# A change to a kernel

A Trainium2 kernel in Tile. Each change is traced through the code before it is run; then its result is given, and at the end why.

## The inputs

The reference program's inputs, by name, type and shape:

~~~text
L0_attn_a_x: float32 [4, 256, 256]
L0_attn_a_W_in: float32 [9248, 256]
L0_attn_a_conv_w: float32 [512, 1, 4]
L0_attn_a_conv_b: float32 [512]
L0_attn_a_A_log: float32 [32]
L0_attn_a_D_param: float32 [512]
L0_attn_a_dt_bias: float32 [32]
L0_attn_a_W_out: float32 [256, 512]
L0_attn_b_Wq: float32 [2048, 256]
L0_attn_b_Wk: float32 [2048, 256]
L0_attn_b_Wv: float32 [4096, 256]
L0_attn_b_Wo: float32 [256, 4096]
L0_attn_b_Wq_conv: float32 [2048, 128, 4]
L0_attn_b_bq_conv: float32 [2048]
L0_attn_b_Wk_conv: float32 [2048, 128, 4]
L0_attn_b_bk_conv: float32 [2048]
L0_attn_b_Wg: float32 [16, 256]
L0_attn_b_bg: float32 [16]
L0_attn_b_Wb: float32 [16, 256]
L0_attn_b_bb: float32 [16]
L0_ffn_gate_w: float32 [16, 256]
L0_ffn_sgate_w: float32 [1, 256]
L0_ffn_w13: float32 [16, 352, 256]
L0_ffn_w2: float32 [16, 256, 176]
L0_ffn_shared_gate_up_w: float32 [1408, 256]
L0_ffn_shared_down_w: float32 [256, 704]
~~~

## The kernel

This version passes the check below. Parts that the changes do not touch are left out, as marked.

~~~python
from contextlib import ExitStack, contextmanager
import concourse.bass as bass
import concourse.tile as tile
from concourse import mybir
from concourse._compat import with_exitstack
from concourse.ap import dram_disjoint_views
from concourse.masks import make_identity
F32 = mybir.dt.float32
FR = mybir.dt.float32r
BF = mybir.dt.bfloat16
I32 = mybir.dt.int32
AF = mybir.ActivationFunctionType
ALU = mybir.AluOpType
AX = mybir.AxisListType
P = 128
NB, SEQ, DM = 4, 256, 256
T = NB * SEQ
NT = T // P
KC = DM // P
MH, MHD, DI = 32, 16, 512
AH, VE = 16, 256
NE, TOPK, EI, SI = 16, 4, 176, 704
EH = EI // 2
NSH = (SI + P - 1) // P
SREST = SI % P
NSLOT = T * TOPK // P + NE - 1
EARLY = 2
SURE = T * TOPK // P + 4
NS2 = NSLOT + NSLOT % 2
HS = SEQ // 2
MASKED = -1.0e30
NO_SYNC = mybir.DependencyInfo(mybir.DependencyClass.NoSync, mybir.DependencyReason.DATA)
PE, ACT, DVE, POOL = (
# ... lines 34 to 39 left out
def stack_kernel(
# ... lines 41 to 57 left out
    a_bbg,
    a_wo,
    f_w13,
    f_w2,
# ... lines 62 to 64 left out
):
    nc = tc.nc
    const = ctx.enter_context(tc.tile_pool(name="const", bufs=1))
    resid = ctx.enter_context(tc.tile_pool(name="resid", bufs=1))
    small = ctx.enter_context(tc.tile_pool(name="small", bufs=1))
    wpool = ctx.enter_context(tc.tile_pool(name="wpool", bufs=3))
    dram = ctx.enter_context(tc.tile_pool(name="dram", bufs=1, space=bass.MemoryType.DRAM))
    psw = ctx.enter_context(tc.tile_pool(name="psw", bufs=4, space=bass.MemoryType.PSUM))
    psacc = ctx.enter_context(tc.tile_pool(name="psacc", bufs=1, space=bass.MemoryType.PSUM))
    def first(fn):
        def run(*args):
            with tc.high_priority(400):
                return fn(*args)
        return run
    @contextmanager
    def behind(*before):
        with ExitStack() as held:
            for ins in before:
                held.enter_context(tc.issue_after(ins))
            yield
    @contextmanager
    def in_order(*engines):
        traced = nc.cur_bb.bb.instructions
        last = traced[-1]
        yield
        start = next(k for k in reversed(range(len(traced))) if traced[k] is last) + 1
        before = {}
        for ins in traced[start:]:
            if ins.engine in engines:
                if ins.engine in before:
                    tc.add_manual_dep(ins, before[ins.engine].name, NO_SYNC, reason="in_order")
                before[ins.engine] = ins
    def bank(name):
        return psw.tile([P, 512], F32, tag="bank", name=name)
    def acc_bank(j, name):
        return psacc.tile([P, 512], F32, tag=f"acc{j}", name=f"{name}_{j}")
    x = resid.tile([P, NT, DM], F32, tag="x", name="x")
# ... lines 102 to 104 left out
    ident = const.tile([P, P], F32, tag="ident", name="ident")
    make_identity(nc, ident)
    upto = const.tile([P, P], F32, tag="upto", name="upto")
# ... lines 108 to 111 left out
    after = const.tile([P, P], F32, tag="after", name="after")
# ... lines 113 to 116 left out
    lit = const.tile([P, 1], F32, tag="lit", name="lit")
    nc.gpsimd.memset(lit, 0.0)
    fpool = rpool = None
    before = const.tile([P, P], BF, tag="before", name="before")
# ... lines 121 to 124 left out
    ones = const.tile([P, P], BF, tag="ones", name="ones")
    nc.gpsimd.memset(ones, 1.0)
    def counted(name, n, step, base, lane_step):
        ci = small.tile([P, n], I32, tag="counted", name=f"{name}_i", bufs=1)
        nc.gpsimd.iota(ci, pattern=[[step, n]], base=base, channel_multiplier=lane_step)
        c = const.tile([P, n], F32, tag=name, name=name)
        nc.vector.tensor_copy(c, ci)
        return c
# ... lines 133 to 135 left out
    convw = const.tile([P, DI // P, 4], F32, tag="convw", name="convw")
    nc.gpsimd.dma_start(convw, m_convw)
    convb = const.tile([P, DI // P], F32, tag="convb", name="convb")
    nc.gpsimd.dma_start(convb, m_convb)
    dpar = const.tile([P, DI // P], F32, tag="dpar", name="dpar")
    nc.gpsimd.dma_start(dpar, m_d)
    dtb = const.tile([P, MH], F32, tag="dtb", name="dtb")
    nc.gpsimd.dma_start(dtb, m_dtb.partition_broadcast(P))
    alog = const.tile([P, MH], F32, tag="alog", name="alog")
    nc.gpsimd.dma_start(alog, m_alog.partition_broadcast(P))
    bbg = const.tile([P, 2 * AH], F32, tag="bbg", name="bbg")
    nc.gpsimd.dma_start(bbg, a_bbg.partition_broadcast(P))
    bconv = const.tile([P, 2, AH], F32, tag="bconv", name="bconv")
    nc.gpsimd.dma_start(bconv, a_bconv)
    def halves(hi, lo, src, hi_eng, lo_eng):
        a = (hi_eng.copy if hi_eng is nc.scalar else hi_eng.tensor_copy)(hi, src)
        return a.ins, lo_eng.tensor_sub(lo, src, hi).ins
    def pair(pool, shape, tag, name, bufs=None):
        kw = {} if bufs is None else {"bufs": bufs}
        return (
            pool.tile(shape, FR, tag=f"{tag}_h", name=f"{name}_h", **kw),
            pool.tile(shape, FR, tag=f"{tag}_l", name=f"{name}_l", **kw),
        )
    def load_split(shape, src, tag, name, hi_eng, lo_eng, bufs=3, sbufs=2, pool=wpool):
        st = pool.tile(shape, F32, tag=f"{tag}_s", name=f"{name}_s", bufs=sbufs)
        nc.sync.dma_start(st, src)
        w = pair(pool, shape, tag, name, bufs)
        halves(w[0], w[1], st, hi_eng, lo_eng)
        return w
    in_turn = False
    def pinned(ins):
        if in_turn:
            tc.keep_in_program_order(ins)
    def matmul(*args, **kw):
        pinned(nc.tensor.matmul(*args, **kw))
    def transpose(*args):
        pinned(nc.tensor.transpose(*args))
    def mm3(ps, a, b, start, stop, **kw):
        matmul(ps, a[0], b[0], start=start, stop=False, **kw)
        matmul(ps, a[0], b[1], start=False, stop=False, **kw)
        matmul(ps, a[1], b[0], start=False, stop=stop, **kw)
    def at(w, *idx):
        return (w[0][idx], w[1][idx])
    def small_w(src, n, name):
        return load_split([P, KC, n], src, f"sw{n}", name, nc.scalar, nc.vector, bufs=1, sbufs=1)
    class Normed:
        def __init__(self, tag, rows=None):
            self.tag, self.rows, self.T, self.tok = tag, rows, [None, None], [None] * NT
            self.mv = small.tile([P, NT, 2], F32, tag="ln_mv", name=f"mv_{tag}", bufs=2)
            self.rstd = small.tile([P, NT], F32, tag="ln_rstd", name=f"rstd_{tag}", bufs=2)
        @first
        def stats(self, half):
            tag, mv = self.tag, self.mv
            H = NT // 2
            s = slice(half * H, (half + 1) * H)
            for i in range(half * H, (half + 1) * H):
                st = small.tile([P, 6], F32, tag="ln_st", name=f"st_{tag}_{i}", bufs=3)
                nc.vector.bn_stats(st, x[:, i, :])
                nc.vector.bn_aggr(mv[:, i, :], st)
            with in_order(DVE):
                ve = small.tile([P, H], F32, tag="ln_ve", name=f"ve_{tag}_{half}", bufs=2)
                nc.vector.tensor_scalar_add(ve, mv[:, s, 1], 1e-5)
                sd = small.tile([P, H], F32, tag="ln_sd", name=f"sd_{tag}_{half}", bufs=2)
                nc.scalar.activation(sd, ve, AF.Sqrt)
                nc.vector.tensor_scalar_mul(ve, ve, -0.5)
                r0 = small.tile([P, H], F32, tag="ln_r0", name=f"r0_{tag}_{half}", bufs=2)
                nc.vector.reciprocal(r0, sd)
                t = small.tile([P, H], F32, tag="ln_t", name=f"t_{tag}_{half}", bufs=2)
# ... lines 204 to 206 left out
                for i in range(half * H, (half + 1) * H):
                    xn = small.tile([P, DM], F32, tag="xn", name=f"xn_{tag}_{i}", bufs=NT)
# ... lines 209 to 213 left out
                    self.tok[i] = xn
            self.last = ins.ins
        @first
        def turn(self, half):
            H = NT // 2
            xT = pair(resid, [P, KC, 512], f"xT{half}", f"xT_{self.tag}_{half}")
            for k in range(KC):
                pt = bank(f"pt_{self.tag}_{half}_{k}")
                for j in range(H):
                    transpose(pt[:, bass.ts(j, P)], self.tok[half * H + j][:, k * P : (k + 1) * P], ident)
                halves(xT[0][:, k], xT[1][:, k], pt, nc.scalar, nc.vector)
            self.T[half] = xT
    def tokens_first(v, zT, first_row, n):
        rows = slice(first_row, first_row + n)
        for i in range(v.shape[1]):
            transpose(v[:, i, :], zT[rows, bass.ts(i, P)], ident[rows, rows])
    def feature_proj(ps, xn, w, half):
        for k in range(KC):
            mm3(ps, w(k), at(xn.T[half], slice(None), k), k == 0, k == KC - 1)
    def narrow_proj(v, xn, w, n, half, name, pool, tag):
        ps = bank(name)
        feature_proj(ps, xn, lambda k: at(w, slice(None), k), half)
        zT = pool.tile([P, 512], F32, tag=tag, name=f"{name}_s")
        nc.scalar.copy(zT[:n], ps[:n, :])
        return lambda: tokens_first(v[:, half * (NT // 2) : (half + 1) * (NT // 2), :], zT, 0, n)
    def log1p_exp_neg_abs(z, n, tag):
        def t(what):
            s = small.tile([P, NT * 2 * AH], F32, tag=f"l1p_{what}", name=f"{what}_{tag}")
            return s[:, : NT * n].rearrange("p (t n) -> p t n", n=n)
# ... lines 243 to 256 left out
    def tile_sums(g, nh, tag):
        res = []
        for what, tri in (("cum", upto), ("rest", after)):
            ps = bank(f"ps_{what}_{tag}")[:, : NT * nh].rearrange("p (t h) -> p t h", h=nh)
            matmul(ps, tri, g, start=True, stop=True)
            s = small.tile([P, NT * MH], F32, tag=what, name=f"{what}_{tag}")
            s = s[:, : NT * nh].rearrange("p (h t) -> p t h", h=nh)
            nc.vector.tensor_copy(s, ps)
            res.append(s)
        return res
    @first
    def rows_to_dram(src, nh, dst, tag):
        per = P // NT
        flat = src.rearrange("p t h -> p (h t)")
        for g in range(nh // per):
            hs = bass.ts(g, per)
            ps = bank(f"ps_rt_{tag}_{g}")
            transpose(ps[:, :P], flat[:, bass.ts(g, P)], ident)
            s = small.tile([P, P], F32, tag="rt", name=f"rt_{tag}_{g}", bufs=2)
            nc.vector.tensor_copy(s, ps[:, :P])
            nc.sync.dma_start(dst[hs].rearrange("h t l -> (h t) l"), s)
# ... lines 278 to 281 left out
        def cols(c, t):
            return c.rearrange("p (b t) h -> p b t h", t=2)[:, :, t, h : h + 1].to_broadcast([P, NB, P])
# ... lines 284 to 296 left out
    def scores(sc, dec, kT, qT, tag, bs=range(NB)):
        for b in bs:
            ps = bank(f"sc_{tag}_{b}")
            first, second = bass.ds(b * SEQ, P), bass.ds(b * SEQ + P, P)
            matmul(ps[:, :SEQ], kT[:, first], qT[:, bass.ts(b, SEQ)], start=True, stop=True)
            matmul(ps[:, SEQ : SEQ + P], kT[:, second], qT[:, second], start=True, stop=True)
            nc.vector.tensor_mul(
                sc[:, b], ps[:, : SEQ + P].rearrange("p (k l) -> p k l", l=P), dec[:, b]
            )
    def add_transposed(acc, half, pool, tag):
        o = pool.tile([P, T], F32, tag="qk1", name=f"oT_{tag}_{half}", bufs=1).rearrange("p (k t) -> p k t", k=KC)
# ... lines 308 to 318 left out
    def mixer_a(xn, nxt):
        NC4 = DI // P
        with ExitStack() as lctx:
            big = lctx.enter_context(tc.tile_pool(name="a_big", bufs=1, reuse_waits="tile"))
            pro = tc.tile_pool(name="a_pro", bufs=2, reuse_waits="tile")
            work = pro.__enter__()
            valT = [big.tile([P, T], F32, tag=f"valT{c}", name=f"valT{c}") for c in range(NC4)]
            val = [big.tile([P, NT, 4, 48], F32, tag=f"val{c}", name=f"val{c}") for c in range(NC4)]
            gateT = [big.tile([P, T], F32, tag=f"gateT{c}", name=f"gateT{c}") for c in range(NC4)]
# ... lines 328 to 330 left out
            def val_gate(c, half):
                if half == 0:
                    wvg[c] = load_split([P, 2, KC, P], m_wvg[c], "w512", f"wvg_{c}", nc.scalar, nc.vector)
                    vps[c] = work.tile([P, NB, SEQ + 3], F32, tag="vp", name=f"vp_{c}")
                    nc.gpsimd.memset(vps[c][:, :, 0:3], 0.0)
                w, vp = wvg[c], vps[c]
                ps = bank(f"ps_val_{c}_{half}")
                feature_proj(ps, xn, lambda k: at(w, slice(None), 0, k), half)
                nc.scalar.copy(vp[:, 2 * half : 2 * half + 2, 3:], ps.rearrange("p (b l) -> p b l", l=SEQ))
                ps = bank(f"ps_gate_{c}_{half}")
                feature_proj(ps, xn, lambda k: at(w, slice(None), 1, k), half)
                nc.scalar.activation(gateT[c][:, bass.ts(half, 512)], ps, AF.Silu)
            def convolve(c):
                vp = vps[c]
                acc = valT[c].rearrange("p (b l) -> p b l", l=SEQ)
                nc.vector.tensor_scalar(
                    acc, vp[:, :, 0:SEQ], convw[:, c, 0:1], convb[:, c : c + 1], ALU.mult, ALU.add
                )
                for j in range(1, 4):
                    nc.vector.scalar_tensor_tensor(
                        acc, vp[:, :, j : j + SEQ], convw[:, c, j : j + 1], acc, ALU.mult, ALU.add
                    )
                nc.scalar.activation(acc, acc, AF.Silu)
            def turn_values(c):
                for half in range(2):
                    pt = bank(f"pt_val_{c}_{half}")
                    for j in range(4):
                        transpose(pt[:, bass.ts(j, P)], valT[c][:, bass.ts(4 * half + j, P)], ident)
                    pv = pt.rearrange("p (t g e d) -> p t g e d", t=4, e=2, d=MHD)
                    for e in range(2):
                        nc.vector.tensor_copy(
                            val[c][:, 4 * half : 4 * half + 4, :, 32 * e : 32 * e + MHD], pv[:, :, :, e, :]
                        )
# ... lines 364 to 366 left out
            def log_decays():
                z = small.tile([P, NT, MH], F32, tag="z_dt", name="z_dt")
                nc.vector.tensor_add(z, zdt, dtb.unsqueeze(1).to_broadcast([P, NT, MH]))
                l1p = log1p_exp_neg_abs(z, MH, "dt")
                nc.vector.scalar_tensor_tensor(z, z, 0.0, l1p, ALU.max, ALU.add)
                ea = small.tile([P, MH], F32, tag="ea", name="ea")
                nc.scalar.activation(ea, alog, AF.Exp)
                nc.vector.scalar_tensor_tensor(
                    z, z, -1.0, ea.unsqueeze(1).to_broadcast([P, NT, MH]), ALU.mult, ALU.mult
                )
                return z
            xn.stats(0)
            xn.turn(0)
            xn.stats(1)
            val_gate(0, 0)
            narrow_proj(zdt, xn, wdt, MH, 0, "ps_dt_0", work, "zT")()
            val_gate(1, 0)
            xn.turn(1)
            narrow_proj(zdt, xn, wdt, MH, 1, "ps_dt_1", work, "zT")()
            z = log_decays()
            val_gate(0, 1)
# ... lines 388 to 393 left out
            cum_d = dram.tile([MH, NT, P], F32, tag="cum_a", name="cum_a")
# ... lines 395 to 402 left out
            work = lctx.enter_context(tc.tile_pool(name="a_work", bufs=2, reuse_waits="tile"))
            def project(h):
                w = load_split([P, 2, KC, P], m_wbc[h], "w512", f"wbc_{h}", nc.scalar, nc.vector)
                dec = work.tile([P, NB, 3, P], F32, tag="dec", name=f"dec_{h}", bufs=5)
                decays(dec, cum_d, cum, rest, h)
                nc.scalar.activation(dec, dec, AF.Exp)
                bc = []
                for s in range(2):
                    t = work.tile([P, T], F32, tag=f"bc{s}", name=f"bc{s}_{h}")
# ... lines 412 to 417 left out
            def score(h, dec, bc):
                scores(dec, dec, bc[0], bc[1], f"a{h}")
                return h, dec
# ... lines 421 to 437 left out
            def drain(pend):
                nonlocal group, yps
                group.append(score(*pend))
                if len(group) == 4:
# ... lines 442 to 446 left out
                    if p == 1:
                        for half in range(2):
                            cols = bass.ts(half, 512)
                            y = gateT[c][:, cols]
                            tmp = work.tile([P, 512], F32, tag="ytmp", name=f"ytmp_{c}_{half}", bufs=1)
# ... lines 452 to 474 left out
            for n, h in enumerate(order):
# ... lines 476 to 483 left out
                if n == 20:
                    for c in range(NC4):
                        wout[c] = load_split([P, DM], m_wout[c], f"wout{c}", f"wout_{c}", nc.scalar, nc.vector, bufs=1, sbufs=1, pool=big)
                    project_out(0, [0, 1])
            drain(pend)
            project_out(0, [2, 3])
            nxt.stats(0)
            project_out(1, [0, 1, 2, 3])
            nxt.turn(0)
            nxt.stats(1)
    def route(tag, lg):
        nk = NT * TOPK
        H = NT // 2
        r = {}
        def t(name, shape, dtype=F32):
            return rpool.tile(shape, dtype, tag=name, name=f"{name}_{tag}")
# ... lines 500 to 527 left out
        def ranks():
            ps = acc_bank(1, f"ps_rank_{tag}")
            pre = ps[:, : NT * NE].rearrange("p (t e) -> p t e", e=NE)
            tot = ps[:, NT * NE : NT * NE + NE]
            matmul(pre, before, mb, start=True, stop=False, skip_group_check=True)
            for j in range(1, NT):
                matmul(
                    pre[:, j:, :], ones, mb[:, : NT - j, :], start=False, stop=j == NT - 1, skip_group_check=True
                )
            for i in range(NT):
                matmul(tot, ones, mb[:, i, :], start=False, stop=i == NT - 1, skip_group_check=True)
            r["pre"], r["tot"] = pre, tot
        @first
        def numbered():
            a, b = cnt
            nc.vector.tensor_single_scalar(a[:, :, NE:], rep[:, :, :NE], 0.0, ALU.is_lt)
            m = t("mask", [P, NT, NE])
            nc.vector.tensor_copy(m, a[:, :, NE:])
            for sh in (1, 2, 4, 8):
                nc.vector.tensor_add(b[:, :, NE:], a[:, :, NE:], a[:, :, NE - sh : 2 * NE - sh])
                a, b = b, a
            nc.vector.tensor_mul(m, m, a[:, :, NE:])
            r["cnt"] = m
# ... lines 551 to 588 left out
        def inverse(q):
            oh = rpool.tile([P, NT, P], FR, tag="oh", name=f"oh_{tag}_{q}", bufs=2)
            js = bass.ts(q, NT)
            def spread(what, n):
                return what[:, js].unsqueeze(2).to_broadcast([P, NT, n])
# ... lines 594 to 596 left out
            os = rpool.tile([P, NT, NS2], FR, tag="os", name=f"os_{tag}_{q}", bufs=2)
# ... lines 598 to 603 left out
        def inverse_sum(q):
            if q == 0:
                r["tab"] = acc_bank(2, f"ps_tab_{tag}")[:, :NS2]
            oh, os = r["inv", q]
            for j in range(NT):
                matmul(
                    r["tab"], oh[:, j], os[:, j], start=q + j == 0, stop=q == TOPK - 1 and j == NT - 1
                )
        @first
        def inverse_table():
            tab = r["tab"]
            ti = fpool.tile([P, NS2], I32, tag="ti", name=f"ti_{tag}")
            nc.vector.tensor_single_scalar(ti, tab, -1.0, ALU.add)
            gi = fpool.tile([P, NS2], I32, tag="gi", name=f"gi_{tag}")
            nc.vector.tensor_single_scalar(gi, ti, T - 1, ALU.bitwise_and)
            wi = fpool.tile([P, NS2], I32, tag="wi", name=f"wi_{tag}")
            nc.vector.tensor_single_scalar(wi, ti, 2 * TOPK * T - 1, ALU.bitwise_and)
            r["gather"], r["scatter"] = gi, wi
        def owners():
# ... lines 623 to 631 left out
            ei = fpool.tile([1, NSLOT], I32, tag="ei", name=f"ei_{tag}")
            nc.vector.tensor_single_scalar(ei, ef, float(NE - 1), ALU.min)
            used = fpool.tile([1, 1], I32, tag="used", name=f"used_{tag}")
            nc.vector.tensor_copy(used, r["end"][0:1, NE - 1 : NE])
            r["owner"], r["used"] = ei, used
        def picked():
            pick = t("pick", [P, TOPK, NT, NE])
            for k in range(TOPK):
                nc.vector.scalar_tensor_tensor(
                    pick[:, k], r["cnt"], float(k + 1), wts[:, :, :NE], ALU.is_equal, ALU.mult
                )
            ck = fpool.tile([P, TOPK, NT], F32, tag="ck", name=f"ck_{tag}")
            nc.vector.tensor_reduce(ck, pick, AX.X, ALU.add)
            r["ck"] = ck
        return r, weights, ranks, numbered, bases, inverse, inverse_sum, inverse_table, owners, picked
    def ffn(tag, xn, nxt):
        nonlocal fpool, rpool, in_turn
        with ExitStack() as fctx:
            fpool = fctx.enter_context(tc.tile_pool(name=f"f_{tag}", bufs=1, reuse_waits="tile"))
            w13 = fpool.tile([P, NE, KC, 2 * EI], F32, tag="w13", name=f"w13_{tag}")
            w2e = fpool.tile([EH, NE, 2, DM], F32, tag="w2e", name=f"w2e_{tag}")
            sdn = fpool.tile([P, NSH, DM], F32, tag="sdn", name=f"sdn_{tag}")
            hT = [fpool.tile([P, T], F32, tag=f"hT{c}", name=f"hT_{tag}_{c}") for c in range(NSH)]
            sg = fpool.tile([P, NT], F32, tag="sg", name=f"sg_{tag}")
            with ExitStack() as lctx:
                rpool = lctx.enter_context(tc.tile_pool(name=f"r_{tag}", bufs=1, reuse_waits="tile"))
                lg = acc_bank(0, f"ps_router_{tag}")[:, : NT * (NE + 1)].rearrange("p (t n) -> p t n", n=NE + 1)
                r, weights, ranks, numbered, bases, inverse, inverse_sum, inverse_table, owners, picked = route(tag, lg)
                wsh = [None] * NSH
                def fetch(c):
                    wsh[c] = load_split([P, 2, KC, P], f_sgu[c], "w512", f"sgu_{tag}_{c}", nc.scalar, nc.gpsimd)
                def up(c, half):
                    w = wsh[c]
                    pg, pu = bank(f"pg_{tag}_{c}_{half}"), bank(f"pu_{tag}_{c}_{half}")
                    feature_proj(pg, xn, lambda k: at(w, slice(None), 0, k), half)
                    feature_proj(pu, xn, lambda k: at(w, slice(None), 1, k), half)
                    if c == 0:
                        route_rows(half, pg)
                    nr = SREST if c == 0 else P
                    s = rpool.tile([P, 512], F32, tag="silu", name=f"silu_{tag}_{c}_{half}", bufs=2)
                    nc.scalar.activation(s[:nr], pg[:nr], AF.Silu)
                    nc.vector.tensor_mul(hT[c][:nr, bass.ts(half, 512)], s[:nr], pu[:nr])
                @first
                def route_rows(half, pg):
                    rows = slice(SREST, SREST + NE + 1)
                    lT = rpool.tile([P, 512], F32, tag="lT", name=f"lT_{tag}_{half}", bufs=1)
                    nc.scalar.copy(lT[rows], pg[rows])
                    tokens_first(lg[:, half * (NT // 2) : (half + 1) * (NT // 2), :], lT, SREST, NE + 1)
                def shared_down(i):
                    acc = acc_bank(i % 4, f"ps_sdn_{tag}_{i}")[:, :DM]
                    for c in range(NSH):
                        nr = SREST if c == 0 else P
                        matmul(acc, hT[c][:nr, bass.ts(i, P)], sdn[:nr, c], start=c == 0, stop=c == NSH - 1)
                    nc.vector.scalar_tensor_tensor(
                        x[:, i, :], acc, sg[:, i : i + 1], x[:, i, :], ALU.mult, ALU.add
                    )
                for c in range(3):
                    fetch(c)
                for e in range(NE):
                    nc.sync.dma_start(w13[:, e], f_w13[e])
# ... lines 692 to 696 left out
                up(2, 0)
                xn.turn(1)
                up(0, 1)
                weights(1)
                nc.scalar.activation(sg, lg[:, :, NE], AF.Sigmoid)
                fetch(3)
                up(1, 1)
                ranks()
                numbered()
                bases()
                fetch(4)
                up(2, 1)
                inverse(0)
                fetch(5)
                up(3, 0)
                inverse(1)
# ... lines 713 to 730 left out
            with ExitStack() as lctx:
                work = lctx.enter_context(tc.tile_pool(name=f"s_{tag}", bufs=3, reuse_waits="tile"))
                yk = nc.dram_tensor(f"yk_{tag}", [TOPK * T, DM], F32, kind="Internal").ap()
                yks = dram_disjoint_views(yk, NSLOT)
                def ring(n, shape, name, pool=work, dtype=F32):
                    return [pool.tile(shape, dtype, tag=f"{name}{i}", name=f"{name}{i}_{tag}", bufs=1) for i in range(n)]
                AHEAD = 6
# ... lines 738 to 747 left out
                def gather(s):
                    xg = xgs[s % AHEAD]
                    nc.gpsimd.indirect_dma_start(
                        out=xg,
                        out_offset=None,
                        in_=xn.rows[:, :],
                        in_offset=bass.IndirectOffsetOnAxis(ap=r["gather"][:, s : s + 1], axis=0),
                        bounds_check=T - 1,
                        oob_is_err=False,
                    )
                def turn(s):
                    ps, xg, xs = px[s % 2], xgs[s % AHEAD], xss[s % 3]
                    for k in range(KC):
                        transpose(ps[:, bass.ts(k, P)], xg[:, bass.ts(k, P)], ident)
                    halves(xs[0], xs[1], ps[:, :DM].rearrange("p (k t) -> p k t", t=P), nc.scalar, nc.vector)
                def expert(s):
                    e = nc.values_load(
                        r["owner"][0:1, s : s + 1],
                        engines=[mybir.EngineType.PE, mybir.EngineType.Activation, mybir.EngineType.DVE],
                        min_val=0,
                        max_val=NE - 1,
                        skip_runtime_bounds_check_because="counts at most 16 experts, and takes the least of that and 15",
                    )
                    st["e", s] = e
                    halves(wss[s % 2][0], wss[s % 2][1], w13[:, e], nc.scalar, nc.vector)
                def gate_up(s):
                    gu, xs, g, h = pgu[s % 2][:, : 2 * EI], xss[s % 3], gs[s % 2], hs[s % 2]
                    for k in range(KC):
                        mm3(gu, at(xs, slice(None), k), at(wss[s % 2], slice(None), k), k == 0, k == KC - 1)
                    nc.scalar.activation(g, gu[:, :EI], AF.Silu)
                    nc.vector.tensor_mul(h, g, gu[:, EI:])
                def turn_back(s):
                    ps, h, ht = ph[s % 2], hs[s % 2], hss[s % 3]
                    for j in range(2):
                        transpose(ps[:EH, bass.ts(j, P)], h[:, bass.ts(j, EH)], ident)
                    nc.vector.tensor_copy(ht, ps[:EH, :DM].rearrange("p (j t) -> p j t", t=P))
                def down_out(s):
                    y, ht, ys = py[s % 2][:, :DM], hss[s % 3], yss[s % 3]
                    for j in range(2):
                        matmul(y, ht[:, j], w2e[:, st["e", s], j, :], start=j == 0, stop=j == 1)
                    nc.scalar.copy(ys, y)
                    nc.gpsimd.indirect_dma_start(
                        out=yks[s][:, :],
                        out_offset=bass.IndirectOffsetOnAxis(ap=r["scatter"][:, s : s + 1], axis=0),
                        in_=ys,
                        in_offset=None,
                        bounds_check=TOPK * T - 1,
                        oob_is_err=False,
                    )
                for s in range(AHEAD):
                    gather(s)
                used = nc.values_load(
                    r["used"][0:1, 0:1],
                    min_val=1,
                    max_val=NSLOT,
                    skip_runtime_bounds_check_because="a sum over the experts of their tokens by 128, rounded up",
                )
                with ExitStack() as arms:
                    for s in range(-2, NSLOT + 2):
                        if s - 2 >= SURE and (s - 2 - SURE) % 2 == 0:
                            arms.enter_context(tc.If(used > s - 2))
                        if 0 <= s + 1 < NSLOT:
                            expert(s + 1)
                        if 0 <= s < NSLOT:
                            gate_up(s)
                        if 0 <= s - 1 < NSLOT:
                            turn_back(s - 1)
                        if 0 <= s - 2 < NSLOT:
                            down_out(s - 2)
                        if 0 <= s + 2 < NSLOT:
                            turn(s + 2)
                        if AHEAD <= s + 2 + AHEAD < NSLOT:
                            gather(s + 2 + AHEAD)
            with ExitStack() as lctx:
                work = lctx.enter_context(tc.tile_pool(name=f"c_{tag}", bufs=3, reuse_waits="tile"))
                nc.scalar.activation(lit, lit, AF.Sqrt)
                yv = yk.rearrange("(k t p) d -> p t k d", k=TOPK, p=P)
                def combine(i):
                    yt = yts[i]
                    if i >= EARLY:
                        shared_down(i)
                    y, ck = [yt[:, k] for k in range(TOPK)], [r["ck"][:, k, i : i + 1] for k in range(TOPK)]
                    for k in range(1, TOPK):
                        nc.scalar.activation(y[k], y[k], AF.Copy, scale=ck[k])
                    nc.vector.scalar_tensor_tensor(x[:, i, :], y[0], ck[0], x[:, i, :], ALU.mult, ALU.add)
                    nc.gpsimd.tensor_add(y[1], y[1], y[2])
                    nc.gpsimd.tensor_add(y[1], y[1], y[3])
                    nc.vector.tensor_add(x[:, i, :], x[:, i, :], y[1])
                    if nxt is None:
                        nc.sync.dma_start(out[i * P : (i + 1) * P, :], x[:, i, :])
                yts = []
                for i in range(NT):
                    yts.append(work.tile([P, TOPK, DM], F32, tag="yt", name=f"yt_{tag}_{i}", bufs=7))
                    nc.sync.dma_start(yts[i], yv[:, i])
                for i in range(NT // 2):
                    combine(i)
                if nxt is not None:
                    nxt.stats(0)
                with behind(*[nxt.last] if nxt is not None else []):
                    for i in range(NT // 2, NT):
                        combine(i)
                if nxt is not None:
                    nxt.turn(0)
                    nxt.stats(1)
    def mixer_b(xn, nxt):
        nonlocal in_turn
        with ExitStack() as lctx:
            big = lctx.enter_context(tc.tile_pool(name="b_big", bufs=1, reuse_waits="tile"))
            work = lctx.enter_context(tc.tile_pool(name="b_work", bufs=2, reuse_waits="tile"))
            xt = pair(big, [P, NT, DM], "xt", "xt_b")
            wbg = small_w(a_wbg, P, "wbg")
            zbg = bank("z_bg")[:, : NT * 2 * AH].rearrange("p (t n) -> p t n", n=2 * AH)
            even = pair(big, [P, NB, HS + 2], "even", "even")
            diff = pair(big, [P, 2, NB, HS + 2], "diff", "diff")
            raws = [big.tile([P, 2, SEQ + 2], F32, tag=f"raw{half}", name=f"raw{half}") for half in range(2)]
            for t in raws:
                nc.gpsimd.memset(t[:, :, 0:2], 0.0)
            for t in even:
                nc.gpsimd.memset(t[:, :, 0:1].bitcast(F32), 0.0)
            for t in diff:
                nc.gpsimd.memset(t[:, :, :, 0:1].bitcast(F32), 0.0)
            spare = [t.rearrange("p a b c -> p (a b c)") for t in pair(work, [P, KC, 2, 512], "o", "spare", 1)]
            n = NB * (HS + 2)
            even2 = [t[:, :n].rearrange("p (b i) -> p b i", b=NB) for t in spare]
            diff2 = [t[:, n : 3 * n].rearrange("p (e b i) -> p e b i", e=2, b=NB) for t in spare]
            for t in spare:
                nc.gpsimd.memset(
                    t[:, : 3 * n].rearrange("p (c i) -> p c i", i=HS + 2)[:, :, 0:1].bitcast(F32), 0.0
                )
            def terms(h, s):
                return (even2, diff2) if h < 2 and s else (even, diff)
            acc = [[acc_bank(2 * half + k, "acc_b") for k in range(KC)] for half in range(2)]
            ALLP = slice(None)
            cum = rest = rows_d = None
            @first
            def log_gates():
                zb = small.tile([P, NT, 2 * AH], F32, tag="z_dt", name="z_b")
                nc.vector.tensor_add(zb, zbg, bbg.unsqueeze(1).to_broadcast([P, NT, 2 * AH]))
                y = small.tile([P, NT * 2 * AH], F32, tag="l1p_y", name="y_beta")
                y = y.rearrange("p (t n) -> p t n", n=2 * AH)
                nc.vector.scalar_tensor_tensor(y, zb, -1.0, zb, ALU.mult, ALU.min)
                nc.scalar.activation(y, y, AF.Exp)
                nc.scalar.activation(y, y, AF.Ln, bias=1.0)
                nc.vector.scalar_tensor_tensor(zb, zb, 0.0, y, ALU.min, ALU.subtract)
                return zb
            @first
            def gate_rows(zb):
                cum, rest = tile_sums(zb[:, :, :AH], AH, "b")
                gated = small.tile([P, AH, NT], F32, tag="gated", name="gated").rearrange("p h t -> p t h")
                nc.vector.tensor_add(gated, cum, zb[:, :, AH:])
                rows_d = dram.tile([AH, NT, P], F32, tag="rows_b", name="rows_b")
                return cum, rest, gated, rows_d
            def fetch(h):
                return load_split([P, 2, KC, P], a_wqk[h], "w512", f"wqk_{h}", nc.scalar, nc.vector)
            def fetch_conv(h, s):
                st = work.tile([P, 6, P], F32, tag="wcv_s", name=f"wcv_{h}_{s}_s", bufs=2)
                nc.sync.dma_start(st[:, 0:4], a_wconv[h, s])
                nc.gpsimd.tensor_add(st[:, 4:6], st[:, 0:4:2], st[:, 1:4:2])
                w = pair(work, [P, 6, P], "wcv", f"wcv_{h}_{s}", 2)
                halves(w[0], w[1], st, nc.scalar, nc.vector)
                return w
            def decay(h):
                decs[h] = work.tile([P, 2, NB, 3, P], F32, tag="dec", name=f"dec_b{h}", bufs=2)
                for i in range(2):
                    dec[h + i] = decs[h][:, i]
                    decays(dec[h + i], rows_d, cum, rest, h + i)
            def exponential(h, each=False):
                d = decs.pop(h)
                for p in [d[:, 0], d[:, 1]] if each else [d]:
                    exp = nc.scalar.activation(p, p, AF.Exp)
                with behind(exp.ins):
                    nc.scalar.activation(lit, lit, AF.Silu)
            def proj(h, w, s, half):
                ps = bank(f"ps_qk_{h}_{s}_{half}")
                feature_proj(ps, xn, lambda k: at(w, ALLP, s, k), half)
                return nc.scalar.copy(raws[half][:, :, 2:], ps.rearrange("p (b l) -> p b l", b=2)).ins
            def neighbours(h, s, which=(0, 1)):
                body = slice(1, HS + 1)
                even, diff = terms(h, s)
                ds = {}
                for half in which:
                    raw, b2 = raws[half], slice(2 * half, 2 * half + 2)
                    halves(
                        even[0][:, b2, body], even[1][:, b2, body], raw[:, :, 2 : SEQ + 2 : 2], nc.vector, nc.vector
                    )
                    d = work.tile([P, 2, 2, HS], F32, tag="d", name=f"d_{h}_{s}_{half}", bufs=2)
                    nc.vector.tensor_sub(
                        d.rearrange("p e b i -> p b i e"),
                        raw[:, :, 1 : SEQ + 1].rearrange("p b (i e) -> p b i e", e=2),
                        raw[:, :, 2:].rearrange("p b (i e) -> p b i e", e=2),
                    )
                    ds[half] = d
                for half in which:
                    b2 = slice(2 * half, 2 * half + 2)
                    done["proj"] = halves(
                        diff[0][:, :, b2, body], diff[1][:, :, b2, body], ds[half], nc.scalar, nc.vector
                    )
            def conv(h, s, w):
                even, diff = terms(h, s)
                ps = [bank(f"ps_cv_{h}_{s}_{i}") for i in range(3)]
                for i, (r, js) in enumerate(
                    ((even, (4, 5)), (at(diff, ALLP, 0), (0, 2)), (at(diff, ALLP, 1), (1, 3)))
                ):
                    for j in range(2):
                        mm3(ps[i], at(w, ALLP, js[j]), at(r, ALLP, ALLP, slice(j, j + HS)), j == 0, j == 1)
                t = work.tile([P, T], F32, tag=f"qk{s}", name=f"qk_{h}_{s}", bufs=2 - s)
                tv = t.rearrange("p (i e) -> p i e", e=2)
                nc.scalar.copy(tv[:, :, 1], ps[0])
                nc.vector.tensor_add(tv[:, :, 0], ps[1], tv[:, :, 1])
                nc.vector.tensor_sub(tv[:, :, 1], tv[:, :, 1], ps[2])
                qk[h, s] = t
            def silu(h, s):
                for half in range(2):
                    c = qk[h, s][:, bass.ts(half, 512)]
                    nc.scalar.activation(c, c, AF.Silu, bias=bconv[:, s, h : h + 1])
            def value_out(h):
                wv = load_split([P, 2, DM], a_wv[h], "w512", f"wv_{h}", nc.scalar, nc.vector)
                wo = load_split([P, 2, DM], a_wo[h], "w512", f"wo_{h}", nc.scalar, nc.vector)
                ps = bank(f"ps_m_{h}")
                for f in range(KC):
                    for v in range(2):
                        mm3(ps[:, bass.ts(f, DM)], at(wv, ALLP, v, bass.ts(f, P)), at(wo, ALLP, v), v == 0, v == 1)
                m[h] = pair(work, [P, KC, DM], "m", f"m_{h}", 3)
                halves(m[h][0], m[h][1], ps.rearrange("p (f d) -> p f d", d=DM), nc.scalar, nc.vector)
            def mixed(g, half):
                o = pair(work, [P, KC, 2, 512], "o", f"o_{g}_{half}", 1)
                mix.append(o)
                for bb in range(2):
                    b = 2 * half + bb
                    for f in range(KC):
                        ps = bank(f"ps_o_{g}_{b}_{f}")
                        pv = ps.rearrange("p (h l) -> p h l", h=2)
                        cf = bass.ts(f, P)
                        mm3(
                            pv.rearrange("p h (t l) -> p h t l", l=P),
                            at(xt, ALLP, 2 * b, cf), at(S[half], ALLP, ALLP, bb, slice(0, 2)), True, False,
                            skip_group_check=True,
                        )
                        mm3(
                            pv[:, :, P:],
                            at(xt, ALLP, 2 * b + 1, cf), at(S[half], ALLP, ALLP, bb, 2), False, True,
                            skip_group_check=True,
                        )
                        c2 = bass.ts(bb, SEQ)
                        done["o"] = halves(o[0][:, f, :, c2], o[1][:, f, :, c2], pv, nc.scalar, nc.vector)
            def add_out(g, half):
                o, ms = mix.pop(), [m.pop(2 * g + i) if half else m[2 * g + i] for i in range(2)]
                for hh in range(2):
                    for k in range(KC):
                        for f in range(KC):
                            mm3(
                                acc[half][k],
                                at(ms[hh], ALLP, f, bass.ts(k, P)),
                                at(o, ALLP, f, hh),
                                g == 0 and hh == 0 and f == 0,
                                g == AH // 2 - 1 and hh == 1 and f == 1,
                            )
            S, m, dec, qk, mix, decs, done = [None, None], {}, {}, {}, [], {}, {}
            def score(h, bs=range(NB)):
                if h % 2 == 0:
                    for half in sorted({b // 2 for b in bs}):
                        S[half] = pair(work, [P, 2, 2, 3, P], f"S{half}", f"S_{h}_{half}", 1)
                d = dec[h]
                scores(d, d, qk[h, 1], qk[h, 0], f"b{h}", bs)
                for b in bs:
                    sb = at(S[b // 2], ALLP, h % 2, b % 2)
                    done["S"] = halves(sb[0], sb[1], d[:, b], nc.scalar, nc.gpsimd)
            in_turn = True
            w = fetch(0)
            zt = narrow_proj(zbg, xn, wbg, 2 * AH, 0, "ps_bg_0", work, "d")
            copied = proj(0, w, 0, 0)
            neighbours(0, 0, [0])
            value_out(0)
            zt()
            with behind(copied, xn.last):
                wcv = [fetch_conv(0, 0), None]
            proj(0, w, 1, 0)
            neighbours(0, 1, [0])
            with behind(copied, xn.last):
                value_out(1)
            xn.turn(1)
            zt = narrow_proj(zbg, xn, wbg, 2 * AH, 1, "ps_bg_1", work, "d")
            proj(0, w, 0, 1)
            zt()
            zb = log_gates()
            neighbours(0, 0, [1])
            proj(0, w, 1, 1)
            neighbours(0, 1, [1])
            conv(0, 0, wcv[0])
            with behind(*done["proj"]):
                w = fetch(1)
                wcv[1] = fetch_conv(0, 1)
                wcv[0] = fetch_conv(1, 0)
            cum, rest, gated, rows_d = gate_rows(zb)
            proj(1, w, 0, 0)
            rows_to_dram(gated, AH, rows_d, "b")
            proj(1, w, 0, 1)
            neighbours(1, 0)
            decay(0)
            conv(0, 1, wcv[1])
            silu(0, 0)
            silu(0, 1)
            exponential(0, True)
            with behind(*done["proj"]):
                for i in range(NT):
                    halves(xt[0][:, i], xt[1][:, i], xn.tok[i], nc.scalar, nc.gpsimd)
            for h in range(1, AH):
                g, odd = h // 2 - 1, h % 2
                if h > 1:
                    score(h - 1, range(NB // 2) if odd else range(NB))
                with behind(done["S"][0] if h > 1 else done["proj"][0]):
                    wcv[1] = fetch_conv(h, 1)
                conv(h, 0, wcv[0])
                proj(h, w, 1, 0)
                proj(h, w, 1, 1)
                neighbours(h, 1)
                if g >= 0:
                    mixed(g, odd)
                with behind(*done.get("o", done["proj"])):
                    silu(h, 0)
                if odd:
                    score(h - 1, range(NB // 2 if h > 1 else 0, NB))
                else:
                    value_out(h)
                if h + 1 < AH:
                    with behind(*done.get("o", ())):
                        w = fetch(h + 1)
                        wcv[0] = fetch_conv(h + 1, 0)
                conv(h, 1, wcv[1])
                silu(h, 1)
                if h + 1 < AH:
                    proj(h + 1, w, 0, 0)
                    proj(h + 1, w, 0, 1)
                    neighbours(h + 1, 0)
                    with behind(*done["proj"]):
                        if h == 1:
                            decay(2)
                        if odd:
                            exponential(h + 1)
                        elif h + 2 < AH:
                            decay(h + 2)
                if g >= 0:
                    add_out(g, odd)
                if odd and h > 1:
                    value_out(h)
            in_turn = False
            score(AH - 1)
            mixed(AH // 2 - 1, 0)
            add_out(AH // 2 - 1, 0)
            add_transposed(acc[0], 0, work, "b")
            nxt.stats(0)
            mixed(AH // 2 - 1, 1)
            add_out(AH // 2 - 1, 1)
            nxt.turn(0)
            add_transposed(acc[1], 1, work, "b")
            nxt.stats(1)
    def ffn_rows(tag):
        return dram.tile([T, DM], F32, tag=f"xn_{tag}", name=f"xn_d_{tag}")
    na, nf1, nb, nf2 = Normed("a"), Normed("f1", ffn_rows("f1")), Normed("b"), Normed("f2", ffn_rows("f2"))
    mixer_a(na, nf1)
    ffn("f1", nf1, nb)
    mixer_b(nb, nf2)
    ffn("f2", nf2, None)
def _laid_out(i):
    import numpy as np
    def k_major(w):
        return w.reshape(w.shape[0], KC, P).transpose(2, 1, 0)
    def padded(w, n):
        return np.concatenate([w, np.zeros((n - w.shape[0],) + w.shape[1:], w.dtype)])
    def chunks(*ws):
        return np.stack([w.reshape(-1, P, KC, P).transpose(0, 3, 2, 1) for w in ws], axis=2)
    a = {n[len("L0_attn_a_") :]: np.asarray(v) for n, v in i.items() if n.startswith("L0_attn_a_")}
    b = {n[len("L0_attn_b_") :]: np.asarray(v) for n, v in i.items() if n.startswith("L0_attn_b_")}
    f = {n[len("L0_ffn_") :]: np.asarray(v) for n, v in i.items() if n.startswith("L0_ffn_")}
    w_in = a["W_in"]
    conv = [b[n].reshape(AH, P, P, 4).transpose(0, 2, 3, 1) for n in ("Wq_conv", "Wk_conv")]
    sgu = f["shared_gate_up_w"]
    def shared(w, *more):
        return np.concatenate([padded(np.concatenate([w[SI - SREST :], *more]), P), w[: SI - SREST]])
    bc = w_in[2 * DI : 2 * DI + 2 * MH * P].reshape(2, MH * P, DM)
    arrays = {
        "x": a["x"].reshape(T, DM),
        "m_wbc": chunks(bc[0], bc[1]),
        "m_wvg": chunks(w_in[:DI], w_in[DI : 2 * DI]),
        "m_wdt": k_major(padded(w_in[2 * DI + 2 * MH * P :], P)),
        "m_convw": a["conv_w"].reshape(DI // P, P, 4).transpose(1, 0, 2),
        "m_convb": a["conv_b"].reshape(DI // P, P).T,
        "m_alog": a["A_log"],
        "m_d": a["D_param"].reshape(DI // P, P).T,
        "m_dtb": a["dt_bias"],
        "m_wout": a["W_out"].T.reshape(DI // P, P, DM),
        "a_wqk": chunks(b["Wq"], b["Wk"]),
        "a_wconv": np.stack(conv, axis=1),
        "a_bconv": np.stack([b[n].reshape(AH, P).T for n in ("bq_conv", "bk_conv")], axis=1),
        "a_wv": b["Wv"].reshape(AH, 2, P, DM).transpose(0, 2, 1, 3),
        "a_wbg": k_major(padded(np.concatenate([b["Wb"], b["Wg"]]), P)),
        "a_bbg": np.concatenate([b["bb"], b["bg"]]),
        "a_wo": b["Wo"].T.reshape(AH, 2, P, DM).transpose(0, 2, 1, 3),
        "f_w13": f["w13"].reshape(NE, 2 * EI, KC, P).transpose(0, 3, 2, 1),
        "f_w2": f["w2"].reshape(NE, DM, 2, EH).transpose(0, 3, 2, 1),
        "f_sgu": chunks(shared(sgu[:SI], f["gate_w"], f["sgate_w"]), shared(sgu[SI:])),
        "f_sdown": shared(f["shared_down_w"].T).reshape(NSH, P, DM).transpose(1, 0, 2),
    }
    return {n: np.ascontiguousarray(v) for n, v in arrays.items()}
def kernel(**inputs):
    import concourse.bacc as _bacc
    import concourse.tile as _tile
    from concourse import mybir as _mybir
    from concourse.bass_utils import run_bass_kernel_spmd as _run
    nc = _bacc.Bacc("TRN2", target_bir_lowering=False, num_devices=1)
    arrays, args = {}, []
    for name, v in _laid_out(inputs).items():
        arrays[f"in_{name}_dram"] = v
        args.append(nc.dram_tensor(f"in_{name}_dram", v.shape, _mybir.dt.from_np(v.dtype), kind="ExternalInput").ap())
    args.append(nc.dram_tensor("out_0_dram", (T, DM), F32, kind="ExternalOutput").ap())
    with _tile.TileContext(nc) as tc:
        stack_kernel(tc, *args)
    r = _run(nc, [arrays], core_ids=[0])
    return r.results[0]["out_0_dram"].reshape(NB, SEQ, DM)
~~~

## The check

Each version is built for the chip and then run in the instruction-level simulator with its race detector on. The run must end, and the outputs must be finite and agree with the reference within bounds. A version can fail by a data race, a semaphore race, a deadlock, NaN or inf, wrong values, a read of memory that it has not written, or a refusal by the build. The simulator fills memory that was never written with NaN and refuses most reads of bytes that still belong to an earlier tile. Tile gives a tile its slot at its first write; tiles of one tag take their slots in the order in which the code first writes them, while other ready work may be reordered; a deadlock over slots is found when the kernel is built. The race detector takes semaphore waits and drains, with what follows from them, as order. Queue order serves between TensorE's matmuls and transposes, except in the row-tile case below; on another engine it does not order a compute instruction's write after an earlier compute instruction's read, whatever the distance. It also counts as data races, when nothing orders them, two engines on one PSUM bank and 32-partition quadrant, reads included; two matmuls from different row tiles of one tiling mode into one bank and quadrant; and two Pool instructions in which different Q7 cores both read or both write the same 16 partitions, the cores being counted from each operand's start partition. A wait on an engine's compute instruction covers its earlier compute instructions. Most reads of SBUF or PSUM bytes last written under another tensor's name are refused, padding included.

## Change 1, to the kernel above

~~~diff
--- before.py
+++ after.py
@@ -1019,31 +1019,32 @@
             neighbours(0, 0, [0])
             value_out(0)
             zt()
+            proj(0, w, 1, 0)
+            xn.turn(1)
+            zt = narrow_proj(zbg, xn, wbg, 2 * AH, 1, "ps_bg_1", work, "d")
             with behind(copied, xn.last):
                 wcv = [fetch_conv(0, 0), None]
-            proj(0, w, 1, 0)
-            neighbours(0, 1, [0])
-            with behind(copied, xn.last):
-                value_out(1)
-            xn.turn(1)
-            zt = narrow_proj(zbg, xn, wbg, 2 * AH, 1, "ps_bg_1", work, "d")
+                neighbours(0, 1, [0])
             proj(0, w, 0, 1)
             zt()
             zb = log_gates()
             neighbours(0, 0, [1])
+            with behind(copied, xn.last):
+                w1 = fetch(1)
+                value_out(1)
             proj(0, w, 1, 1)
             neighbours(0, 1, [1])
+            w = w1
             conv(0, 0, wcv[0])
-            with behind(*done["proj"]):
-                w = fetch(1)
-                wcv[1] = fetch_conv(0, 1)
-                wcv[0] = fetch_conv(1, 0)
             cum, rest, gated, rows_d = gate_rows(zb)
             proj(1, w, 0, 0)
             rows_to_dram(gated, AH, rows_d, "b")
+            with behind(*done["proj"]):
+                wcv[1] = fetch_conv(0, 1)
+                wcv[0] = fetch_conv(1, 0)
+            decay(0)
             proj(1, w, 0, 1)
             neighbours(1, 0)
-            decay(0)
             conv(0, 1, wcv[1])
             silu(0, 0)
             silu(0, 1)
@@ -1067,6 +1068,9 @@
                     silu(h, 0)
                 if odd:
                     score(h - 1, range(NB // 2 if h > 1 else 0, NB))
+                    if h == 1:
+                        with behind(*done["S"]):
+                            decay(2)
                 else:
                     value_out(h)
                 if h + 1 < AH:
@@ -1080,8 +1084,6 @@
                     proj(h + 1, w, 0, 1)
                     neighbours(h + 1, 0)
                     with behind(*done["proj"]):
-                        if h == 1:
-                            decay(2)
                         if odd:
                             exponential(h + 1)
                         elif h + 2 < AH:
~~~

### Trace

1. The diff, hunk by hunk.
   - Hunk 1a: `proj(0, w, 1, 0)`, `xn.turn(1)` and the second `narrow_proj` move ahead of `fetch_conv(0, 0)`. `neighbours(0, 1, [0])` goes inside the `behind`. Touches `raws[0]`, tag "d" (bufs 2), "bank" (4), "wcv" (2).
   - Hunk 1b: `value_out(1)` moves after `neighbours(0, 0, [1])`, preceded by a new early `w1 = fetch(1)`. Touches "w512_h"/"w512_l" (3) and "w512_s" (2).
   - Hunk 1c: `w = w1` after `proj(0, w, 1, 1)`; `fetch_conv(0, 1)` and `fetch_conv(1, 0)` move after `rows_to_dram`; `decay(0)` comes before `proj(1, w, 0, 1)`.
   - Hunks 2 and 3: `decay(2)` moves from after `neighbours(2, 0)` to after `score(0)`, behind `done["S"]`.

2. Hunk 1a, `raws[0]`. It is written by `proj(0, w, 0, 0)`, read by `neighbours(0, 0, [0])`, rewritten by `proj(0, w, 1, 0)`, read by `neighbours(0, 1, [0])`. Does another write slip in before the last read? `proj(0, w, 0, 1)` copies into `raws[half]` with half = 1, a different tile. The next write of `raws[0]` is `proj(1, w, 0, 0)`, traced later, so Tile's dependency tracking covers it.

3. Hunk 1a, tag "d", two slots. First writes come in the order zT_0, d_0_0_0, zT_1, d_0_1_0, d_0_0_1. zT_0 is freed by `zt()` before `proj(0, w, 1, 0)`. d_0_0_0 ends with its `halves`. While zT_1 is held, d_0_1_0 takes the other slot. d_0_0_1 needs one back: `zt()` for zT_1 is traced ahead of it, and its transposes precede any TensorE work that needs d_0_0_1. No cycle there. `xn.turn(1)` sits before the half-1 projections that read `xn.T[1]`.

4. Hunk 1b, tag "w512". `load_split` has `bufs=3`, and both `fetch` and `value_out` use "w512" in `wpool`. Four names matter:
   - w_0 from `w = fetch(0)`: read by `proj(0, w, 0, 0)`, `proj(0, w, 1, 0)`, `proj(0, w, 0, 1)` and last by `proj(0, w, 1, 1)`.
   - wv_0, wo_0: read only by `value_out(0)`, then free.
   - w1: read first by `proj(1, w, 0, 0)`, after `w = w1`.
   - wv_1, wo_1: read by the matmuls of `value_out(1)`.

   Trip: w_0 slot A, wv_0 B, wo_0 C. After `value_out(0)`, B and C are free. `w1 = fetch(1)` takes B, wv_1 takes C, and wo_1 needs a slot.

5. Who can release a slot for wo_1?
   - A is released after `proj(0, w, 1, 1)`, traced after `value_out(1)`.
   - B is released after the h = 1 projections, later still.
   - C is released after `value_out(1)`'s own matmuls, `mm3(ps[...], at(wv, ...), at(wo, ...))`, which read wo_1.

   So only A could help, if TensorE ran `proj(0, w, 1, 1)` ahead of `value_out(1)`.

6. May the scheduler do so? `in_turn = True` is set before `w = fetch(0)` and remains until after the loop. `mm3` calls `matmul`, which calls `pinned`, hence `tc.keep_in_program_order(ins)`. Both groups of matmuls are pinned, so `proj(0, w, 1, 1)` follows `value_out(1)`. The cycle: write of wo_1 → slot A → `proj(0, w, 1, 1)` → matmuls of `value_out(1)` → wo_1.

7. Could the slot order dodge it, with w1 taking its slot after wo_1? Tiles of one tag are first written in code order, and `fetch(1)` is traced before `value_out(1)`, so w1 has its slot first. The `behind` edges only add order. In the earlier version the live set at `value_out(1)` was w_0, wv_1, wo_1, exactly three, with `fetch(1)` after both; now it is four. The `_h` and `_l` tags have the same count, so both run out.

8. Hunk 1c. "wcv" has two slots: wcv(0,0) is freed by `conv(0, 0, ...)`, traced before both moved fetches, and wcv(0,1) and wcv(1,0) fit. `done["proj"]` is set by `neighbours(0, 1, [1])` before its use. `decay(0)` needs `cum`, `rest` and `rows_d`, which exist after `gate_rows` and `rows_to_dram`. The body of `decays` is left out, but its arguments are unchanged.

9. Hunks 2 and 3. Tag "dec", bufs 2: decs[0] and decs[2] take both slots. `exponential(2)` pops `decs[2]` later in the same trip, so it is present. `decay(4)` at h = 2 comes after `score(1)`, the last reader of decs[0]. `done["S"]` is set by `score(0)`. Nothing is wrong here.

10. Weighing. The only fault found is the four-live-tiles cycle on "w512" with three slots. It does not depend on timing, since both slot order and TensorE order are fixed. It should surface when the kernel is built, before any simulated access. The forecast is a deadlock over slots.

Verdict before the run: it deadlocks (chance of passing: 4 in 100).

### Result

The version deadlocked.

~~~text
DeadlockException: Deadlock detected!
Tile wcv_1_1_s_5907 (needed by I-5908, InstDMACopy from kernel.py::904) is waiting for a slot of tag 'wcv_s' of pool 'b_work' (bufs=2); all of that tag's slots are held by wcv_0_1_s_5802, wcv_1_0_s_5809.
Tile wv_2_s_6214 (needed by I-6215, InstDMACopy from kernel.py::161) is waiting for a slot of tag 'w512_s' of pool 'wpool' (bufs=2); all of that tag's slots are held by wo_1_s_5716, wqk_2_s_6020.
Tile wo_1_h_5718 (needed by I-5720, InstTensorCopy from kernel.py::151) is waiting for a slot of tag 'w512_h' of pool 'wpool' (bufs=3); all of that tag's slots are held by wqk_0_h_5573, wqk_1_h_5706, wv_1_h_5712.
If the tiles on a line above must be live at the same time, raise bufs= for their tag or give some of them another tag.
  line 1165, in kernel: with _tile.TileContext(nc) as tc:
~~~

## Trying a fix

Step 7 and the cycle of step 6 found this. The last Tile line is its proof: `wo_1_h_5718` waits while `wqk_0_h_5573`, `wqk_1_h_5706` and `wv_1_h_5712` hold `bufs=3`. The `wcv_s` and `w512_s` lines concern later fetches stuck behind it. `fetch(1)` must follow `value_out(1)`.

~~~diff
--- before.py
+++ after.py
@@ -1031,6 +1031,6 @@
             neighbours(0, 0, [1])
             with behind(copied, xn.last):
+                value_out(1)
                 w1 = fetch(1)
-                value_out(1)
             proj(0, w, 1, 1)
             neighbours(0, 1, [1])
~~~

With the two lines swapped, wqk_0, wv_1 and wo_1 fill the three slots, and `value_out(1)` can run. Its matmuls then free two slots, one of which wqk_1 takes, still ahead of `proj(0, w, 1, 1)` in the code. Staging with two slots drains in the same order. The remaining risk is a hidden fault in the other moves: the "d" tag, the banks with `z_bg` live, or `decays`, whose body is left out. The recounted slots show none. Chance of passing: 85 in 100.

The patched version passed the check.

The run confirms that the swap removes the deadlock; the patched version was not run on a chip. The patch cures the fault: `w1 = fetch(1)` stays ahead of `proj(0, w, 1, 1)`, giving up only its place ahead of `value_out(1)`. "`fetch(1)` must follow `value_out(1)`" is too strong: a fourth buffer on the pair's tags would also fit the live set, given the space. The change's other moves passed only together.

## Why change 1 failed

The deciding rule comes from the check's statement and the code: tiles of one tag are first written in code order, and `pinned` keeps the TensorE calls in program order while `in_turn` is True. Before the change, `fetch(1)` came after both `value_out(1)` and `proj(0, w, 1, 1)`, so the live set never exceeded `bufs=3`. The patch restores the first of those two orders, and that is enough.

On a chip. The build stops while the instructions are being ordered, so no program exists and nothing reaches a chip.

The trace in hindsight. The forecast was right. Steps 4 to 7 decided it: they counted the live tiles and found the pinned TensorE order that closes the cycle. One slip is in step 4: "Four names matter" stands over six names (w_0, wv_0, wo_0, w1, wv_1, wo_1); the four live ones counted in step 7 are right. Step 6 inferred what `tc.keep_in_program_order` does from its name, and the deadlock fits that. Step 8 set aside the left-out body of `decays`. The failing run stopped before that could matter, but the patched version keeps the moves of steps 8 and 9 and passed with them, so the check found no second fault there.

To carry over. When a fetch is hoisted above other users of its tag and the order of the readers is fixed, as by matmuls pinned in program order, count the tiles of that tag that are live at each first write, including an older one whose last reader is traced later, and compare the count with bufs.
